# A change to a kernel

A Trainium2 kernel in raw Bass. Each change is traced through the code before it is run; then its result is given, and at the end why.

## The inputs

From the reference program:

~~~python
kernel_name = 'mk_sandwich_d1_jaxref_r8_c48d06'
~~~

The reference program's inputs, by name, type and shape:

~~~text
L0_attn_x: float32 [8, 256, 512]
L0_attn_Win: float32 [64, 512]
L0_attn_bin: float32 [64]
L0_attn_ln1_w: float32 [4, 64]
L0_attn_ln1_b: float32 [4, 64]
L0_attn_phz_re: float32 [4, 64]
L0_attn_phz_im: float32 [4, 64]
L0_attn_lc_re: float32 [4, 64]
L0_attn_lc_im: float32 [4, 64]
L0_attn_sc_lin: float32 [4, 64]
L0_attn_ln2_w: float32 [4, 64]
L0_attn_ln2_b: float32 [4, 64]
L0_attn_W1: float32 [4, 256, 64]
L0_attn_b1: float32 [4, 256]
L0_attn_W2: float32 [4, 64, 256]
L0_attn_b2: float32 [4, 64]
L0_attn_lnl_w: float32 [64]
L0_attn_lnl_b: float32 [64]
L0_attn_Wout: float32 [512, 64]
L0_attn_bout: float32 [512]
L0_ffn_Wq: float32 [64, 512]
L0_ffn_Wr: float32 [48, 64]
L0_ffn_aux_keys: float32 [128, 64]
L0_ffn_aux_values: float32 [128, 512]
L0_ffn_Wvd: float32 [32, 512]
L0_ffn_Wvu: float32 [512, 32]
L0_ffn_Wu1: float32 [128, 512]
L0_ffn_bu1: float32 [128]
L0_ffn_Wu2: float32 [1, 128]
L0_ffn_bu2: float32 [1]
L0_ffn_gate_w1: float32 []
L0_ffn_gate_bias: float32 []
L0_ffn_log_rel: float32 [128]
~~~

## The kernel

This version passes the check below. Parts that the changes do not touch are left out, as marked.

~~~python
from contextlib import ExitStack
import numpy as np
from concourse import mybir
ALU = mybir.AluOpType
ACT = mybir.ActivationFunctionType
AX = mybir.AxisListType
F32, BF16 = mybir.dt.float32, mybir.dt.bfloat16
P = 128
DEPTH, DIM, DFF, VOCAB = 4, 64, 256, 512
SEQS, LEN = 8, 256
TOK = SEQS * LEN
TILES = TOK // P
GT = 4
GROUPS = TILES // GT
GW = GT * P
# ... lines 16 to 21 left out
VC = VOCAB // P
BOT, RDIM, NSLOT, VB, UH = 64, 48, 128, 32, 128
EPS = 1e-5
# ... lines 25 to 27 left out
UNITS = DEPTH * GROUPS
ZD = DIM + 1
MA, MQ, MU = ZD + UH + BOT, ZD + UH, ZD
MW = ZD + UH + BOT + VB
AW = MW - ZD
SW = 2 * NSLOT
CH = {n: i * DEPTH for i, n in enumerate(["re", "im", "lre", "lim", "scl", "w", "b"])}
# ... lines 35 to 54 left out
PAIRS = TILES // 2
ROWS = 3 * 32
def build(nc, x, xT, win, binb, ch, c64, w1d, w2n, b1, b2b, late, mraw, kd, wr, woutb, srow, out):
    with ExitStack() as ctx:
        def sb(name, shape, dtype=F32):
            return ctx.enter_context(nc.sbuf_tensor(name, shape, dtype))
        def sem(name):
            return ctx.enter_context(nc.semaphore(name))
        X = sb("X", [P, TILES, VOCAB])
        XT = sb("XT", [P, GROUPS, VC, GW])
        T = XT[:, 0:2].rearrange("p g c t -> p (g c t)").rearrange("p (t n) -> p t n", t=TILES)
        Q = XT[:, 2, 0:2].rearrange("p c t -> p (c t)").rearrange("p (k n) -> p k n", k=PAIRS)
        AY = XT[:, 2, 2:4].rearrange("p c t -> p (c t)").rearrange("p (t n) -> p t n", t=TILES)
        ident = sb("ident", [P, P])
        ones = sb("ones", [P, P])
# ... lines 70 to 94 left out
        M = sb("M", [P, VC, MW])
# ... lines 96 to 120 left out
        F = sb("F", [P, TILES, P])
        XA = sb("XA", [P, TILES, MW])
# ... lines 123 to 135 stand in the diff
        DQ = sb("DQ", [P, 2, 2, 2 * VB])
        JX = XA[:, TILES - 2:TILES, :].rearrange("p t n -> p (t n)")[:, 0:VOCAB]
        MF = wcc
# ... lines 139 to 147 left out
        pst = ctx.enter_context(nc.psum_tensor("bank", [P, 8, 512], F32))
        bank = [pst[:, i, :] for i in range(8)]
        T1B, T2B = bank[0], bank[1]
        LB = T2B
# ... lines 152 to 159 left out
        SB = bank[2:6]
        EB, YB = bank[0], bank[1][:, 0:4 * VB]
        OB = bank[6:8]
# ... lines 163 to 167 left out
        pool_step = sem("pool_step")
# ... lines 169 to 172 left out
        lt_ready, bp_mm, bp_read, cs_mm, cs_read, m_done, mf_set, mf_done, zm_eps = (sem(n) for n in (
            "lt_ready", "bp_mm", "bp_read", "cs_mm", "cs_read", "m_done", "mf_set", "mf_done", "zm_eps"))
        xa_mm, xa_read = sem("xa_mm"), sem("xa_read")
# ... lines 176 to 178 left out
        x_mean, x_sq, w2_mm, w2_read = sem("x_mean"), sem("x_sq"), sem("w2_mm"), sem("w2_read")
        x_stats, x_ve, x_rstd, bn_done, h0_mm, h0_done = (sem(n) for n in (
            "x_stats", "x_ve", "x_rstd", "bn_done", "h0_mm", "h0_done"))
        sq1, ss1, rs1, z1, t1, y1, u1, v1, w1, a1 = (sem(n + "1") for n in (
            "squared", "sumsq", "rstd", "z", "turned", "y", "u", "v", "w", "h_added"))
        sq2, ss2, rs2, z2, t2, e2, f2, g2, a2 = (sem(n + "2") for n in (
            "squared", "sumsq", "rstd", "z", "turned", "z_out", "hidden", "silu", "h_added"))
        gr_mm, gr_prod, gr_c, oc_done, rho_done, v1_step, v1_ve, r1_ready = (sem(n) for n in (
            "gr_mm", "gr_prod", "gr_c", "oc_done", "rho_done", "v1_step", "v1_ve", "r1_ready"))
# ... lines 188 to 197 stand in the diff
            "f_done", "f_tr", "ft_ready", "o_mm", "out_ready", "s_out"))
        def c6c(name, a=0, b=None):
            lo, hi = C64[name]
            return c6[:, lo + a:(hi if b is None else lo + b)]
        def ltc(name):
            return lt[:, LATE[name][0]:LATE[name][1]]
        def chc(name):
            return chp[:, CH[name]:CH[name] + DEPTH]
        def rows(ap, n, w):
            return ap.unsqueeze(2).to_broadcast([ap.shape[0], n, w])
# ... lines 208 to 214 left out
        T2 = cvst[:, :, T20:T20 + LEN // 2]
        both = cvst[:, :, TA0 + 1:TA0 + 1 + 2 * LEN].rearrange("p l (a n) -> p l a n", a=2)
# ... lines 217 to 229 stand in the diff
        @block.sync
        def _(sp):
# ... lines 232 to 256 left out
        def _(pool):
# ... lines 258 to 264 left out
            pool.affine_select(out=ident[:, :], in_=ident[:, :], compare_op=ALU.not_equal, fill=1.0, base=0,
                               pattern=[[-1, P]], channel_multiplier=1).then_inc(pool_step, 1)
            pool.affine_select(out=centre[:, :], in_=centre[:, :], compare_op=ALU.not_equal, fill=1.0 - 1.0 / DIM,
                               base=0, pattern=[[-1, DIM]], channel_multiplier=1).then_inc(pool_step, 1)
            pool.wait_ge(pool_step, 8)
            pool.affine_select(out=centre[:, :], in_=centre[:, :], compare_op=ALU.not_equal, fill=1.0 - 1.0 / DIM,
# ... lines 271 to 276 stand in the diff
            pool.tensor_tensor(pol[:, 7, :], pol[:, 6, :], nhalf[:, 0:DEPTH], ALU.pow).then_inc(polar_inv, 1)
            def input_rstd(g):
# ... lines 279 to 288 left out
            def norm(u, summed, done):
                g = u % GROUPS
                pool.wait_ge(summed, u + 1)
                pool.tensor_tensor(RS[:, g, :], SS[:, g, :], nhalf[:, :], ALU.pow).then_inc(done, 1)
            def step(s):
# ... lines 294 to 308 left out
            def cross(g):
# ... lines 310 to 316 left out
            def rho(g):
                pool.wait_ge(oc_done, g + 1)
                pool.tensor_tensor(RHO[:, g * GT:(g + 1) * GT], OC[:, g, 0, :], nhalf[:, :], ALU.pow) \
                    .then_inc(rho_done, 1)
            def first_rstd(g):
                pool.wait_ge(v1_ve, g + 1)
                pool.tensor_tensor(R1X[:, g * GT:(g + 1) * GT], VV[:, 2, g * GT:(g + 1) * GT], nhalf[:, :],
                                   ALU.pow).then_inc(r1_ready, 1)
            pool.wait_ge(polar_inv, 1)
            input_rstd(0)
            pool.tensor_scalar(NXM[:, 0:GT], MV[:, :, 0], -float(VOCAB) ** -0.5, 0.0, ALU.mult, ALU.add) \
# ... lines 328 to 369 stand in the diff
                link(pool.tensor_tensor(w, gs, XQ[:, a:b, 1], ALU.mult))
                link(pool.tensor_tensor(w, w, XQ[:, a:b, 0], ALU.add))
# ... lines 372 to 382 stand in the diff
            act.wait_ge(s_ch, 16)
            for L in range(DEPTH):
                act.activation(cvst[:, L, MX0:MX0 + DIM], centre[:, :], ACT.Copy,
                               scale=chp[:, CH["scl"] + L:CH["scl"] + L + 1])
            act.activation(cvst[:, :, LW0], chc("w"), ACT.Copy)
            act.activation(cvst[:, :, LB0], chc("b"), ACT.Copy).then_inc(cv_store, 1)
# ... lines 389 to 403 left out
            def mix_rows():
                act.wait_ge(bp_mm, 1)
                act.activation(M[:, :, 0:ZD], LB[:, 0:VC * ZD].rearrange("p (c d) -> p c d", c=VC),
                               ACT.Copy).then_inc(bp_read, 1)
            def column_means():
                act.wait_ge(cs_mm, 1)
# ... lines 410 to 416 stand in the diff
                act.activation(NXM[:, a:b], HK[g].rearrange("p (j d) -> p j d", j=GT)[:, :, DIM], ACT.Copy,
                               scale=-float(VOCAB) ** -0.5).then_inc(x_mean, 1)
# ... lines 419 to 451 left out
            def square(u, ready, done):
                g = u % GROUPS
                if ready is not None:
                    act.wait_ge(*ready)
                act.activation(SQ[:, g, :, 0:DIM], H[g], ACT.Square, scale=float(DIM) ** -0.5).then_inc(done, 1)
# ... lines 457 to 461 left out
            def last_z(u):
                act.wait_ge(t1, u + 1)
                act.wait_ge(u1, UNITS)
                act.activation(ZL[:, u % GROUPS, :], T1B[0:ZD, :], ACT.Copy).then_inc(y1, 1)
            def z_out(u):
                L = u // GROUPS
# ... lines 468 to 470 left out
                act.activation(Z2[:, u % GROUPS, :], T2B[:, 0:HW], ACT.Identity, scale=w1r[:, W1W + L:W1W + L + 1],
                               bias=w1r[:, W1B + L:W1B + L + 1]).then_inc(e2, 1)
            def silu2(u, a):
                g, L = u % GROUPS, u // GROUPS
                act.wait_ge(f2, u + 1)
                act.activation(HD[:, u % 2, a, :].rearrange("p (h n) -> p h n", h=2), FB[a], ACT.Silu,
                               bias=b1r[:, 2 * L + a:2 * L + a + 1]).then_inc(g2, 1)
# ... lines 478 to 490 stand in the diff
                    z_out(s - 2)
                if 0 <= s - 1 < UNITS:
                    square(s - 1, (a1, s), sq2)
                if ffn:
                    silu2(s - 2, 0)
# ... lines 496 to 503 stand in the diff
                if t == 0:
                    act.wait_ge(xa_mm, 3 * GT)
                act.activation(Q[:, t // 2, (t % 2) * BOT:(t % 2 + 1) * BOT], T[:, t, UH:UH + BOT], ACT.Copy, scale=R1X[:, t:t + 1]).then_inc(q_done, 1)
            def gelu(p):
                act.wait_ge(u_done, 2 * p + 2)
                act.activation(T[:, 2 * p:2 * p + 2, 0:UH], T[:, 2 * p:2 * p + 2, 0:UH],
                               ACT.Gelu_apprx_tanh).then_inc(gelu_done, 1)
            def qt_out(p):
                act.wait_ge(q_tr, p + 1)
                act.activation(QT[:, p, :], QB[p % 2][:, 0:P], ACT.Copy).then_inc(qt_done, 1)
            def exps(k):
# ... lines 515 to 521 left out
            def e_out(k):
                act.wait_ge(e_tr, k + 1)
                if k >= 2:
                    act.wait_ge(y_mm, 2 * k - 2)
                act.activation(ET[:, k % 2, :], EB[:, 0:2 * P], ACT.Copy).then_inc(et_ready, 1)
            def y_out(k):
                act.wait_ge(y_mm, 2 * k + 2)
                act.activation(AY[:, 2 * k:2 * k + 2, VB:2 * VB],
                               YB.rearrange("p (t n) -> p t n", t=2)[:, :, 0:VB], ACT.Copy).then_inc(y_read, 1)
            def f_out(k):
                act.wait_ge(f_tr, k + 1)
# ... lines 533 to 567 stand in the diff
            def link(ins):
                chain[0] += 1
                ins.then_inc(dve_step, 1)
                dve.wait_ge(dve_step, chain[0])
# ... lines 572 to 689 left out
            def sum_squares(u, squared, done):
                g = u % GROUPS
                dve.wait_ge(squared, u + 1)
                dve.tensor_reduce(SS[:, g, :], SQ[:, g, :, :], AX.X, ALU.add).then_inc(done, 1)
# ... lines 694 to 700 left out
            def scale(u, ready, done):
                g = u % GROUPS
                dve.wait_ge(ready, u + 1)
                dve.tensor_tensor(by_tile(Z[:, g, 0:HC]), H[g], rows(RS[:, g, :], GT, DIM), ALU.mult).then_inc(done, 1)
            def scale_last(u):
                g = u % GROUPS
                dve.wait_ge(rs1, u + 1)
                if u == UNITS:
                    dve.wait_ge(pool_zero, 2)
                dve.tensor_tensor(F[:, g * GT:(g + 1) * GT, 0:DIM], H[g], rows(RS[:, g, :], GT, DIM),
                                  ALU.mult).then_inc(z1, 1)
# ... lines 712 to 733 left out
            def step(s):
# ... lines 735 to 762 left out
                if s < UNITS:
                    modulate(s)
                if conv:
# ... lines 766 to 778 stand in the diff
                                  ALU.add).then_inc(oc_done, 1)
            def first_variance(g):
                tiles = slice(g * GT, (g + 1) * GT)
                dve.wait_ge(rho_done, g + 1)
                dve.scalar_tensor_tensor(out=VV[:, 0, tiles], in0=RHO[:, tiles], scalar=-0.5 * EPS * VOCAB * VOCAB,
                                         in1=OC[:, g, 1, :], op0=ALU.mult, op1=ALU.add).then_inc(v1_step, 1)
# ... lines 785 to 790 left out
            def project(p):
                for t in (2 * p, 2 * p + 1):
                    dve.wait_ge(am_mm, 2 * p + 2)
                    dve.wait_ge(rho_done, t // GT + 1)
                    dve.scalar_tensor_tensor(out=T[:, t, 0:AW], in0=AB[t // GT][:, t % 2, 0:AW], scalar=RHO[:, t:t + 1],
                                             in1=XA[:, t, ZD:MW], op0=ALU.mult, op1=ALU.add).then_inc(t_done, 1)
            def unscore(p):
# ... lines 798 to 802 left out
            def learned(p):
# ... lines 804 to 809 left out
            def select(k):
                bank = [SB[k % 2 * 2 + j] for j in range(2)]
# ... lines 812 to 822 left out
                for j in range(2):
                    t = 2 * k + j
                    dve.wait_ge(top_marked, t + 1)
                    dve.scalar_tensor_tensor(out=AM[:, t, :], in0=REP[:, t % 4, :], scalar=SHIFT,
                                             in1=bank[j][:, NSLOT:SW], op0=ALU.add, op1=ALU.min).then_inc(sc_read, 1)
# ... lines 828 to 831 left out
            input_stats(0)
# ... lines 833 to 902 stand in the diff
                dve.wait_ge(a_scaled, k // 2 + 1)
# ... lines 904 to 907 left out
                dve.reciprocal(RES[:, a:b], ES[:, a:b]).then_inc(es_inv, 1)
                dve.wait_ge(dots_in, k + 1)
                dve.tensor_reduce(XQ[:, a:b, :], DQ[:, k % 2].rearrange("p t (i d) -> p t i d", i=2), AX.X,
                                  ALU.add).then_inc(dots_done, 1)
# ... lines 912 to 966 stand in the diff
            pe.wait_ge(win_ready, 1)
            for c in range(VC):
                last = pe.matmul(WMB[:, 0:DIM], ones[:, :], winc[:, c, :], start=(c == 0), stop=(c == VC - 1))
            last.then_inc(win_mean, 1)
            def setup_ffn():
# ... lines 972 to 977 left out
            def mix_columns():
# ... lines 979 to 984 left out
            def column_sums():
                pe.wait_ge(bp_read, 1)
# ... lines 987 to 1002 stand in the diff
                pe.wait_ge(late_read, LATE_OUTS[i - 1]) if i >= 1 else pe.wait_ge(xa_read, x_seen(LATE0))
# ... lines 1004 to 1039 left out
            def turn1(u):
# ... lines 1041 to 1050 left out
            def mix_in(u):
# ... lines 1052 to 1054 left out
                    pe.wait_ge(cv_store, 1)
                for j in range(GT):
# ... lines 1057 to 1071 stand in the diff
            def hidden(u):
                g, L = u % GROUPS, u // GROUPS
                pe.wait_ge(e2, u + 1)
# ... lines 1075 to 1080 stand in the diff
                    for h in range(2):
                        last = pe.matmul(FB[a][:, h, :],
# ... lines 1083 to 1085 left out
            def project(u):
# ... lines 1087 to 1098 left out
                last.then_inc(a2, 1)
            def step(s):
                ffn = 0 <= s - 2 < UNITS
                turn1(s)
# ... lines 1103 to 1109 stand in the diff
                    first_h(2)
                    first_h(3)
                if ffn:
                    hidden(s - 2)
# ... lines 1114 to 1120 stand in the diff
                pe.wait_ge(y1, UNITS + g + 1)
                pe.wait_ge(z1, UNITS + g + 1)
# ... lines 1123 to 1126 left out
            def mixed(p):
# ... lines 1128 to 1134 left out
            def turn_q(p):
# ... lines 1136 to 1138 left out
                else:
                    pe.wait_ge(g2, 2 * UNITS)
                pe.transpose(QB[p % 2][:, 0:P], Q[:, p, :], ident[:, :]).then_inc(q_tr, 1)
            def scores(k):
                pe.wait_ge(qt_done, k + 1)
# ... lines 1144 to 1171 stand in the diff
            def memory(k):
                pe.wait_ge(et_ready, k + 1)
# ... lines 1174 to 1180 stand in the diff
            def turn_f(k, after):
                i = min(i for i in range(len(BATCHES)) if 2 * k + 2 <= BATCHES[i][1])
                pe.wait_ge(f_done, i + 1)
                pe.wait_ge(et_ready, after)
# ... lines 1185 to 1189 left out
            def output(t):
                pe.wait_ge(ft_ready, t // 2 + 1)
                if t >= 2:
# ... lines 1193 to 1224 stand in the diff
    from concourse.bass_utils import run_bass_kernel_spmd
    a = {k.split("_", 2)[2] if k.startswith("L0_attn_") else k[7:]: np.asarray(v) for k, v in inputs.items()}
# ... lines 1227 to 1259 left out
~~~

## The check

Each version is built for the chip and then run in the instruction-level simulator with its race detector on. The run must end, and the outputs must be finite and agree with the reference within bounds. A version can fail by a data race, a semaphore race, a deadlock, NaN or inf, wrong values, a read of memory that it has not written, or a refusal by the build. The simulator fills memory that was never written with NaN and refuses most reads of bytes that still belong to an earlier tile. The race detector takes semaphore waits and drains, with what follows from them, as order. Queue order serves between TensorE's matmuls and transposes, except in the row-tile case below; on another engine it does not order a compute instruction's write after an earlier compute instruction's read, whatever the distance. It also counts as data races, when nothing orders them, two engines on one PSUM bank and 32-partition quadrant, reads included; two matmuls from different row tiles of one tiling mode into one bank and quadrant; and two Pool instructions in which different Q7 cores both read or both write the same 16 partitions, the cores being counted from each operand's start partition. A wait on an engine's compute instruction covers its earlier compute instructions. Most reads of SBUF or PSUM bytes last written under another tensor's name are refused, padding included.

## Change 1, to the kernel above

~~~diff
--- before.py
+++ after.py
@@ -123,13 +123,16 @@
         HD = sb("HD", [P, 2, 2, GW])
         BN = sb("BN", [P, GT, 6])
         MV = sb("MV", [P, GT, 2])
-        NXM, VX, RX, R1X, LRN, NMX, ES, RES, R16, K2P = (sb(n, [P, TILES]) for n in (
-            "NXM", "VX", "RX", "R1X", "LRN", "NMX", "ES", "RES", "R16", "K2P"))
+        NXM, VX, RX, R1X, LRN, NMX, ES, RES, K2P = (sb(n, [P, TILES]) for n in (
+            "NXM", "VX", "RX", "R1X", "LRN", "NMX", "ES", "RES", "K2P"))
         OC = sb("OC", [P, GROUPS, 2, GT])
-        RHO = sb("RHO", [P, TILES])
         VV = sb("VV", [P, 3, TILES])
         XQ = sb("XQ", [P, TILES, 2])
-        GX = sb("GX", [P, 10, TILES])
+        GX = sb("GX", [P, 8, TILES])
+        C1 = sb("C1", [P, 3, TILES])
+        C2 = sb("C2", [P, 3, TILES])
+        RHO = C2[:, 1, :]
+        minus = sb("minus", [P, TILES])
         M8 = sb("M8", [P, 2, 8])
         GA = sb("GA", [P, 24, TILES])
         gsum = sb("gsum", [P, 4])
@@ -188,10 +191,10 @@
         am_mm, t_done, u_done, q_done, q_tr, qt_done, s_mm, gelu_done, lrn_done = (sem(n) for n in (
             "am_mm", "t_done", "u_done", "q_done", "q_tr", "qt_done", "s_mm", "gelu_done", "lrn_done"))
         top_found, top_marked, sc_read, am_max = (sem(n) for n in ("top_found", "top_marked", "sc_read", "am_max"))
-        ga_step, var_ready, ln_in, ln_out, gsum_in, gsum_mm, gsum_read, sig_in, sig_out, gate_in, gate_out = (
-            sem(n) for n in ("ga_step", "var_ready", "ln_in", "ln_out", "gsum_in", "gsum_mm", "gsum_read", "sig_in",
+        ga_step, ln_in, ln_out, gsum_in, gsum_mm, gsum_read, sig_in, sig_out, gate_in, gate_out = (
+            sem(n) for n in ("ga_step", "ln_in", "ln_out", "gsum_in", "gsum_mm", "gsum_read", "sig_in",
                              "sig_out", "gate_in", "gate_out"))
-        gate_done, k2_done, a_scaled = sem("gate_done"), sem("k2_done"), sem("a_scaled")
+        gsum_done, k2_done, a_scaled, mean_in = sem("gsum_done"), sem("k2_done"), sem("a_scaled"), sem("mean_in")
         e_ready, e_tr, et_ready, y_mm, y_read, dots_in, dots_done, es_inv, gx_step, mix_ready = (sem(n) for n in (
             "e_ready", "e_tr", "et_ready", "y_mm", "y_read", "dots_in", "dots_done", "es_inv", "gx_step", "mix_ready"))
         f_done, f_tr, ft_ready, o_mm, out_ready, s_out = (sem(n) for n in (
@@ -217,13 +220,9 @@
         STEPS = UNITS + GROUPS
         LATE0, LATES = 4, 5
         LATE_OUTS = (2, 4, 5, 7, 8)
-        XSTEP = {1: (0, 1), 2: (2, 3), 3: (4,), 16: (5,), 17: (6, 7, 8),
-                 18: (9, 10, 11), 19: (12, 13, 14, 15)}
-        SELS = PAIRS
-        BATCHES = ((0, 4), (4, 8), (8, 12), (12, 14), (14, 16))
-        LAST = [e // 2 - 1 for _, e in BATCHES]
-        MIXLAG = 3
-        FIN = {4: (0,), 5: (1,), 6: (2,), 7: (3,), 8: (4,), 9: (5, 6), 10: (7,)}
+        XSTEP = {1: (0, 1, 2), 2: (3,), 3: (4,), 9: (5,), 10: (6,), 11: (7,), 12: (8,), 13: (9,), 14: (10,), 15: (11,)}
+        XBANK = {1: bank[6], 2: bank[7]}
+        BATCHES = ((0, 4), (4, 8), (8, 12), (12, 16))
         def x_seen(s):
             return sum(len(v) for k, v in XSTEP.items() if k < s)
         block = ctx.enter_context(nc.Block())
@@ -271,6 +270,9 @@
                                base=-DIM, pattern=[[-1, DIM]], channel_multiplier=1).then_inc(pool_step, 1)
             pool.wait_ge(pool_step, 9)
             pool.memset(F[:, :, DIM:96], 0.0).then_inc(pool_zero, 1)
+            pool.memset(C2[:, 0, :], 1.0).then_inc(pool_step, 1)
+            pool.memset(C2[:, 2, :], 0.0).then_inc(pool_step, 1)
+            pool.memset(minus[:, :], -1.0).then_inc(pool_step, 1)
             pool.wait_ge(pool_zero, 1)
             pool.memset(F[:, :, DIM], 1.0).then_inc(pool_zero, 1)
             pool.wait_ge(polar_q, 1)
@@ -328,42 +330,68 @@
                 .then_inc(x_mean, 1)
             centre_m(0)
             centre_m(1)
-            for s in range(STEPS):
-                step(s)
-                if s == 3:
-                    pool.wait_ge(h0_mm, GROUPS)
-                    pool.memset(MF[:, :, ZD:96], 0.0).then_inc(mf_set, 1)
-                    pool.wait_ge(mf_set, 1)
-                    pool.memset(MF[:, :, ZD], float(VOCAB) ** -0.5).then_inc(mf_set, 1)
-                g = s - UNITS - 1
-                if g >= 0:
-                    cross(g)
-                    if g >= 1:
-                        first_rstd(g - 1)
-                    rho(g)
-            cross(3)
-            first_rstd(2)
-            rho(3)
-            first_rstd(3)
-            pool.wait_ge(r1_ready, GROUPS)
-            pool.tensor_scalar(R16[:, :], R1X[:, :], 16.0, 0.0, ALU.mult, ALU.add).then_inc(k2_done, 1)
-            pool.wait_ge(var_ready, 1)
-            pool.tensor_scalar(K2P[:, :], GA[:, 1, :], 256.0, 256.0 * EPS, ALU.mult, ALU.add).then_inc(k2_done, 1)
-            for g in range(GROUPS):
+            def carried(g):
                 pool.wait_ge(t_done, (g + 1) * GT)
+                pool.wait_ge(r1_ready, g + 1)
                 if g == 0:
                     pool.wait_ge(xa_mm, 3 * GT)
                 pool.tensor_tensor(AY[:, g * GT:(g + 1) * GT, 0:VB], T[:, g * GT:(g + 1) * GT, UH + BOT:AW],
                                    rows(R1X[:, g * GT:(g + 1) * GT], GT, VB), ALU.mult).then_inc(a_scaled, 1)
-            pool.wait_ge(k2_done, 2)
-            pool.wait_ge(gate_done, 1)
             chain = [0]
             def link(ins):
                 chain[0] += 1
                 ins.then_inc(gx_step, 1)
                 pool.wait_ge(gx_step, chain[0])
-            for a, b in BATCHES:
-                gs, w, zr, rr, al, fo, yg = (GX[:, i, a:b] for i in range(7))
+            def gate_variance():
+                pool.wait_ge(r1_ready, GROUPS)
+                link(pool.tensor_tensor(GA[:, 0, :], R1X[:, :], R1X[:, :], ALU.mult))
+                link(pool.tensor_scalar(GA[:, 1, :], GA[:, 0, :], -EPS, 1.0, ALU.mult, ALU.add))
+                pool.tensor_scalar(GA[:, 2, :], GA[:, 1, :], 1.0, 1.0, ALU.mult, ALU.add).then_inc(ln_in, 1)
+            def mix_constants():
+                link(pool.tensor_scalar(C1[:, 0, :], R1X[:, :], 16.0, 0.0, ALU.mult, ALU.add))
+                pool.tensor_tensor(C1[:, 1, :], C1[:, 0, :], RHO, ALU.mult).then_inc(k2_done, 1)
+                pool.tensor_scalar(K2P[:, :], GA[:, 1, :], 256.0, 256.0 * EPS, ALU.mult, ALU.add).then_inc(k2_done, 1)
+                link(pool.tensor_tensor(GA[:, 21, :].rearrange("p (g j) -> p g j", g=GROUPS), OC[:, :, 0, :],
+                                        RHO.rearrange("p (g j) -> p g j", g=GROUPS), ALU.mult))
+                pool.tensor_tensor(F[:, :, ZD], NXM[:, :], GA[:, 21, :], ALU.mult).then_inc(k2_done, 1)
+                pool.tensor_scalar(F[:, :, ZD + 1], NXM[:, :], -1.0, 0.0, ALU.mult, ALU.add).then_inc(k2_done, 1)
+            def gate_log():
+                pool.wait_ge(ln_in, 1)
+                link(pool.tensor_scalar(GA[:, 4, :], GA[:, 2, :], 1.0, 1.0, ALU.subtract, ALU.mult))
+                link(pool.tensor_scalar(GA[:, 5, :], GA[:, 4, :], 0.0, 1.0, ALU.is_equal, ALU.mult))
+                link(pool.tensor_tensor(GA[:, 6, :], GA[:, 4, :], GA[:, 5, :], ALU.add))
+                link(pool.tensor_tensor(GA[:, 7, :], GA[:, 6, :], minus[:, :], ALU.pow))
+                link(pool.tensor_tensor(GA[:, 10, :], GA[:, 1, :], GA[:, 7, :], ALU.mult))
+                link(pool.tensor_tensor(GA[:, 11, :], GA[:, 5, :], GA[:, 1, :], ALU.mult))
+            def gate_sum():
+                pool.wait_ge(ln_out, 1)
+                link(pool.tensor_tensor(GA[:, 12, :], GA[:, 3, :], GA[:, 10, :], ALU.mult))
+                pool.tensor_tensor(GA[:, 13, :], GA[:, 12, :], GA[:, 11, :], ALU.add).then_inc(mean_in, 1)
+            def gate_learned():
+                pool.wait_ge(lrn_done, TILES)
+                pool.tensor_scalar(GA[:, 8, :], LRN[:, :], ltc("bu2"), -80.0, ALU.add, ALU.max).then_inc(sig_in, 1)
+            def gate_level():
+                pool.wait_ge(sig_out, 1)
+                link(pool.tensor_scalar(GA[:, 17, :], GA[:, 9, :], 1.0, 0.4, ALU.add, ALU.mult))
+                link(pool.tensor_tensor(GA[:, 18, :], GA[:, 17, :], minus[:, :], ALU.pow))
+                pool.wait_ge(gsum_done, 1)
+                link(pool.tensor_tensor(GA[:, 19, :], GA[:, 18, :], GA[:, 14, :], ALU.add))
+                link(pool.tensor_scalar(GA[:, 20, :], GA[:, 19, :], 0.0, 5.0, ALU.max, ALU.min))
+                link(pool.tensor_scalar(GA[:, 21, :], GA[:, 20, :], 0.5, 1.0 / 1.5, ALU.subtract, ALU.mult))
+                link(pool.tensor_scalar(GA[:, 22, :], GA[:, 21, :], 0.0, 1.0, ALU.max, ALU.min))
+                link(pool.tensor_scalar(GA[:, 23, :], GA[:, 22, :], ltc("gw"), ltc("gb"), ALU.mult, ALU.add))
+                pool.tensor_scalar(GA[:, 15, :], GA[:, 23, :], -80.0, 80.0, ALU.max, ALU.min).then_inc(gate_in, 1)
+            def gate():
+                pool.wait_ge(gate_out, 1)
+                link(pool.tensor_scalar(GA[:, 16, :], GA[:, 16, :], 1.0, 1.0, ALU.mult, ALU.add))
+                link(pool.tensor_tensor(GA[:, 19, :], GA[:, 16, :], minus[:, :], ALU.pow))
+                link(pool.tensor_scalar(GA[:, 20, :], GA[:, 19, :], 0.05, 1.0, ALU.is_ge, ALU.mult))
+                link(pool.tensor_tensor(GA[:, 4, :], GA[:, 20, :], GA[:, 19, :], ALU.mult))
+            def mix(i):
+                a, b = BATCHES[i]
+                gs, w, zr, out = C1[:, 2, a:b], GX[:, 0, a:b], GX[:, 1, a:b], GX[:, 5:8, a:b]
+                if i == 0:
+                    pool.wait_ge(k2_done, 4)
                 pool.wait_ge(dots_done, b // 2)
                 pool.wait_ge(es_inv, b // 2)
                 link(pool.tensor_tensor(gs, RES[:, a:b], GA[:, 4, a:b], ALU.mult))
@@ -372,11 +400,45 @@
                 link(pool.tensor_tensor(w, w, gs, ALU.mult))
                 link(pool.tensor_tensor(w, w, K2P[:, a:b], ALU.add))
                 link(pool.tensor_tensor(zr, w, nhalf[:, 0:b - a], ALU.pow))
-                pool.tensor_tensor(yg, zr, gs, ALU.mult)
-                link(pool.tensor_tensor(rr, zr, R16[:, a:b], ALU.mult))
-                pool.tensor_tensor(F[:, a:b, ZD], rr, NXM[:, a:b], ALU.mult)
-                link(pool.tensor_scalar(al, rr, 1.0, 1.0, ALU.mult, ALU.add))
-                pool.tensor_tensor(fo, al, RHO[:, a:b], ALU.mult).then_inc(mix_ready, 1)
+                link(pool.tensor_tensor(GX[:, 2:5, a:b], C1[:, :, a:b], zr.unsqueeze(1).to_broadcast([P, 3, b - a]),
+                                        ALU.mult))
+                pool.tensor_tensor(out, GX[:, 2:5, a:b], C2[:, :, a:b], ALU.add).then_inc(mix_ready, 1)
+            for s in range(UNITS + 1):
+                step(s)
+                if s == 3:
+                    pool.wait_ge(h0_mm, GROUPS)
+                    pool.memset(MF[:, :, ZD:96], 0.0).then_inc(mf_set, 1)
+                    pool.wait_ge(mf_set, 1)
+                    pool.memset(MF[:, :, ZD:ZD + 2], float(VOCAB) ** -0.5).then_inc(mf_set, 1)
+            cross(0)
+            cross(1)
+            rho(0)
+            first_rstd(0)
+            norm(UNITS + 2, ss1, rs1)
+            carried(0)
+            rho(1)
+            cross(2)
+            first_rstd(1)
+            rho(2)
+            norm(UNITS + 3, ss1, rs1)
+            first_rstd(2)
+            cross(3)
+            rho(3)
+            carried(1)
+            carried(2)
+            first_rstd(3)
+            gate_variance()
+            gate_log()
+            mix_constants()
+            gate_sum()
+            gate_learned()
+            gate_level()
+            gate()
+            mix(0)
+            mix(1)
+            carried(3)
+            mix(2)
+            mix(3)
         @block.scalar
         def _(act):
             act.wait_ge(pool_step, 9)
@@ -410,7 +472,7 @@
                 act.activation(CSUM[:, :], LB[:, 0:MW], ACT.Copy, scale=-1.0 / VOCAB).then_inc(cs_read, 1)
             def x_out(t):
                 act.wait_ge(xa_mm, t + 1)
-                act.activation(XA[:, t, :], LB[:, 0:MW], ACT.Copy).then_inc(xa_read, 1)
+                act.activation(XA[:, t, :], XBANK.get(t, LB)[:, 0:MW], ACT.Copy).then_inc(xa_read, 1)
             def input_squares(g):
                 a, b = g * GT, (g + 1) * GT
                 act.wait_ge(h0_mm, g + 1)
@@ -478,13 +540,21 @@
             def step(s):
                 if s < GROUPS:
                     square(s, (h0_done, s + 1), sq1)
+                if s == 2:
+                    x_out(0)
                 if s + 1 < GROUPS:
                     input_squares(s + 1)
+                if s == 2:
+                    x_out(1)
+                    x_out(2)
                 ffn = 0 <= s - 2 < UNITS
                 if s < UNITS:
                     silu1(s)
                 else:
                     last_z(s)
+                if s >= 3:
+                    for t in XSTEP.get(s - 1, ()):
+                        x_out(t)
                 if GROUPS <= s + 1 < STEPS:
                     square(s + 1, (a2, s - GROUPS + 2), sq1)
                 if ffn:
@@ -496,8 +566,6 @@
                     silu2(s - 2, 1)
                 if 0 <= s - LATE0 < LATES:
                     setup_late(s - LATE0)
-                for t in XSTEP.get(s, ()):
-                    x_out(t)
             def scaled(t):
                 act.wait_ge(t_done, t + 1)
                 act.wait_ge(r1_ready, t // GT + 1)
@@ -533,35 +601,100 @@
                 if k >= 2:
                     act.wait_ge(o_mm, 2 * k - 2)
                 act.activation(FT[:, k % 2, :], EB[:, 0:2 * P], ACT.Copy).then_inc(ft_ready, 1)
-            for s in range(STEPS):
-                if s == 0:
-                    mix_rows()
-                    column_means()
+            def log_variance():
+                act.wait_ge(ln_in, 1)
+                act.activation(GA[:, 3, :], GA[:, 2, :], ACT.Ln).then_inc(ln_out, 1)
+            def learned_exp():
+                act.wait_ge(sig_in, 1)
+                act.activation(GA[:, 9, :], GA[:, 8, :], ACT.Exp, scale=-1.0).then_inc(sig_out, 1)
+            def gate_exp():
+                act.wait_ge(gate_in, 1)
+                act.activation(GA[:, 16, :], GA[:, 15, :], ACT.Exp, scale=-1.0).then_inc(gate_out, 1)
+            mix_rows()
+            column_means()
+            for s in range(UNITS + 1):
                 step(s)
                 if s == 0:
                     ffn_out()
-            for p in range(PAIRS):
-                scaled(2 * p)
-                scaled(2 * p + 1)
-                gelu(p)
-                if p >= 1:
-                    qt_out(p - 1)
-            qt_out(PAIRS - 1)
-            act.wait_ge(ln_in, 1)
-            act.activation(GA[:, 3, :], GA[:, 2, :], ACT.Ln).then_inc(ln_out, 1)
-            for k in range(SELS + MIXLAG):
-                if k < SELS:
-                    exps(k)
-                    e_out(k)
-                    y_out(k)
-                if k == 1:
-                    act.wait_ge(sig_in, 1)
-                    act.activation(GA[:, 9, :], GA[:, 8, :], ACT.Exp, scale=-1.0).then_inc(sig_out, 1)
-                if k == 2:
-                    act.wait_ge(gate_in, 1)
-                    act.activation(GA[:, 16, :], GA[:, 15, :], ACT.Exp, scale=-1.0).then_inc(gate_out, 1)
-                for p in FIN.get(k, ()):
-                    f_out(p)
+            last_z(UNITS + 1)
+            square(UNITS + 2, (a2, UNITS - 1), sq1)
+            z_out(UNITS - 1)
+            silu2(UNITS - 1, 0)
+            silu2(UNITS - 1, 1)
+            last_z(UNITS + 2)
+            scaled(0)
+            scaled(1)
+            x_out(12)
+            scaled(2)
+            scaled(3)
+            square(UNITS + 3, (a2, UNITS), sq1)
+            gelu(0)
+            x_out(13)
+            scaled(4)
+            scaled(5)
+            gelu(1)
+            qt_out(0)
+            x_out(14)
+            scaled(6)
+            scaled(7)
+            gelu(2)
+            gelu(3)
+            last_z(UNITS + 3)
+            x_out(15)
+            scaled(8)
+            scaled(9)
+            gelu(4)
+            qt_out(1)
+            qt_out(2)
+            scaled(10)
+            scaled(11)
+            qt_out(3)
+            gelu(5)
+            scaled(12)
+            scaled(13)
+            qt_out(4)
+            gelu(6)
+            qt_out(5)
+            gelu(7)
+            log_variance()
+            exps(0)
+            exps(1)
+            learned_exp()
+            e_out(0)
+            exps(2)
+            y_out(0)
+            e_out(1)
+            gate_exp()
+            qt_out(6)
+            scaled(14)
+            scaled(15)
+            y_out(1)
+            e_out(2)
+            exps(3)
+            qt_out(7)
+            y_out(2)
+            exps(4)
+            e_out(3)
+            y_out(3)
+            e_out(4)
+            f_out(0)
+            y_out(4)
+            exps(5)
+            f_out(1)
+            exps(6)
+            e_out(5)
+            f_out(2)
+            y_out(5)
+            e_out(6)
+            exps(7)
+            y_out(6)
+            e_out(7)
+            f_out(3)
+            y_out(7)
+            f_out(4)
+            f_out(5)
+            f_out(6)
+            f_out(7)
         @block.vector
         def _(dve):
             chain = [0]
@@ -766,13 +899,16 @@
                     sum_squares(s - 1, sq2, ss2)
                 if s == LATE0 + 2:
                     score_rows()
-            def gram(g):
+            def gram_products(g):
                 tiles = slice(g * GT, (g + 1) * GT)
+                if g >= 1:
+                    dve.wait_ge(oc_done, g)
                 dve.wait_ge(gr_mm, g + 1)
                 dve.wait_ge(z1, UNITS + g + 1)
                 dve.tensor_tensor(DT[:, 0, :].rearrange("p (j d) -> p j d", j=GT),
                                   GB[g][:, 0:GT * ZD].rearrange("p (j d) -> p j d", j=GT), F[:, tiles, 0:ZD],
                                   ALU.mult).then_inc(gr_prod, 1)
+            def gram_sums(g):
                 dve.wait_ge(gr_prod, g + 1)
                 dve.wait_ge(gr_c, g + 1)
                 dve.tensor_reduce(OC[:, g, :, :], DT[:, :, :].rearrange("p a (j d) -> p a j d", j=GT), AX.X,
@@ -833,70 +969,28 @@
             for k in range(4):
                 table_level(k, 0, DEPTH)
             first_h(0)
-            for s in range(STEPS):
+            for s in range(UNITS + 1):
                 step(s)
                 if s == LATE0 + 3:
                     dve.wait_ge(late_read, LATE_OUTS[2])
                     dve.tensor_scalar(ZM[DIM:ZD, DIM:ZD], ZM[DIM:ZD, DIM:ZD], float(VOCAB) ** 2 * EPS, None,
                                       ALU.add).then_inc(zm_eps, 1)
-                g = s - UNITS - 1
-                if g >= 1:
-                    first_variance(g - 1)
-                if g >= 0:
-                    gram(g)
-                if g >= 1:
-                    project(g - 1)
             steps = [0]
             def gstep(ins):
                 steps[0] += 1
                 ins.then_inc(ga_step, 1)
                 dve.wait_ge(ga_step, steps[0])
-            def gate_variance():
-                dve.wait_ge(r1_ready, GROUPS)
-                gstep(dve.tensor_tensor(GA[:, 0, :], R1X[:, :], R1X[:, :], ALU.mult))
-                dve.tensor_scalar(GA[:, 1, :], GA[:, 0, :], -EPS, 1.0, ALU.mult, ALU.add).then_inc(var_ready, 1)
-                dve.wait_ge(var_ready, 1)
-                dve.tensor_scalar(GA[:, 2, :], GA[:, 1, :], 1.0, None, ALU.add).then_inc(ln_in, 1)
-                dve.wait_ge(ln_in, 1)
-                gstep(dve.tensor_scalar(GA[:, 4, :], GA[:, 2, :], 1.0, None, ALU.subtract))
-                gstep(dve.tensor_scalar(GA[:, 5, :], GA[:, 4, :], 0.0, None, ALU.is_equal))
-                gstep(dve.tensor_tensor(GA[:, 6, :], GA[:, 4, :], GA[:, 5, :], ALU.add))
-                dve.tensor_tensor(GA[:, 11, :], GA[:, 5, :], GA[:, 1, :], ALU.mult)
-                gstep(dve.reciprocal(GA[:, 7, :], GA[:, 6, :]))
-                gstep(dve.tensor_tensor(GA[:, 10, :], GA[:, 7, :], GA[:, 1, :], ALU.mult))
             def gate_sum():
-                dve.wait_ge(ln_out, 1)
-                gstep(dve.tensor_tensor(GA[:, 12, :], GA[:, 3, :], GA[:, 10, :], ALU.mult))
-                gstep(dve.tensor_tensor(GA[:, 13, :], GA[:, 12, :], GA[:, 11, :], ALU.add))
+                dve.wait_ge(mean_in, 1)
                 dve.tensor_reduce(gsum[:, 0:1], GA[:, 13, :], AX.X, ALU.add).then_inc(gsum_in, 1)
-            def gate_learned():
-                dve.wait_ge(lrn_done, TILES)
-                dve.tensor_scalar(GA[:, 8, :], LRN[:, :], ltc("bu2"), -80.0, ALU.add, ALU.max).then_inc(sig_in, 1)
             def gate_mean():
                 dve.wait_ge(gsum_mm, 1)
-                dve.tensor_scalar(gsum[:, 1:2], OB[1][:, 0:1], 1.0 / TOK, 1e-6, ALU.mult, ALU.add) \
+                dve.tensor_scalar(gsum[:, 1:2], bank[1][:, VOCAB - 1:VOCAB], 1.0 / TOK, 1e-6, ALU.mult, ALU.add) \
                     .then_inc(gsum_read, 1)
                 dve.wait_ge(gsum_read, 1)
                 gstep(dve.reciprocal(gsum[:, 2:3], gsum[:, 1:2]))
-                gstep(dve.tensor_scalar(GA[:, 14, :], GA[:, 13, :], gsum[:, 2:3], 0.5, ALU.mult, ALU.mult))
-            def gate_level():
-                dve.wait_ge(sig_out, 1)
-                gstep(dve.tensor_scalar(GA[:, 17, :], GA[:, 9, :], 1.0, None, ALU.add))
-                gstep(dve.reciprocal(GA[:, 18, :], GA[:, 17, :]))
-                gstep(dve.scalar_tensor_tensor(out=GA[:, 19, :], in0=GA[:, 18, :], scalar=2.5, in1=GA[:, 14, :],
-                                               op0=ALU.mult, op1=ALU.add))
-                gstep(dve.tensor_scalar(GA[:, 20, :], GA[:, 19, :], 0.0, 5.0, ALU.max, ALU.min))
-                gstep(dve.tensor_scalar(GA[:, 21, :], GA[:, 20, :], 0.5, 1.0 / 1.5, ALU.subtract, ALU.mult))
-                gstep(dve.tensor_scalar(GA[:, 22, :], GA[:, 21, :], 0.0, 1.0, ALU.max, ALU.min))
-                gstep(dve.tensor_scalar(GA[:, 23, :], GA[:, 22, :], ltc("gw"), ltc("gb"), ALU.mult, ALU.add))
-                dve.tensor_scalar(GA[:, 15, :], GA[:, 23, :], -80.0, None, ALU.max).then_inc(gate_in, 1)
-            def gate():
-                dve.wait_ge(gate_out, 1)
-                gstep(dve.tensor_scalar(GA[:, 0, :], GA[:, 16, :], 1.0, None, ALU.add))
-                gstep(dve.reciprocal(GA[:, 19, :], GA[:, 0, :]))
-                dve.wait_ge(k2_done, 2)
-                dve.scalar_tensor_tensor(out=GA[:, 4, :], in0=GA[:, 19, :], scalar=0.05, in1=GA[:, 19, :],
-                                         op0=ALU.is_ge, op1=ALU.mult).then_inc(gate_done, 1)
+                dve.tensor_scalar(GA[:, 14, :], GA[:, 13, :], gsum[:, 2:3], 0.5, ALU.mult,
+                                  ALU.mult).then_inc(gsum_done, 1)
             def dots(k):
                 a, b = 2 * k, 2 * k + 2
                 dve.wait_ge(y_read, k + 1)
@@ -912,55 +1006,93 @@
             def factors(i):
                 a, b = BATCHES[i]
                 dve.wait_ge(mix_ready, i + 1)
-                dve.tensor_tensor(F[:, a:b, 0:ZD], F[:, a:b, 0:ZD], rows(GX[:, 5, a:b], b - a, ZD), ALU.mult)
-                dve.tensor_tensor(F[:, a:b, 96:P], AY[:, a:b, VB:2 * VB], rows(GX[:, 6, a:b], b - a, VB),
+                dve.tensor_tensor(F[:, a:b, 0:ZD + 1], F[:, a:b, 0:ZD + 1], rows(GX[:, 6, a:b], b - a, ZD + 1), ALU.mult)
+                dve.tensor_tensor(F[:, a:b, 96:P], AY[:, a:b, VB:2 * VB], rows(GX[:, 7, a:b], b - a, VB),
                                   ALU.mult).then_inc(f_done, 1)
             def finish(t):
                 dve.wait_ge(o_mm, t + 1)
-                dve.scalar_tensor_tensor(out=X[:, t, :], in0=X[:, t, :], scalar=GX[:, 4, t:t + 1], in1=OB[t % 2][:, :],
+                dve.scalar_tensor_tensor(out=X[:, t, :], in0=X[:, t, :], scalar=GX[:, 5, t:t + 1], in1=OB[t % 2][:, :],
                                          op0=ALU.mult, op1=ALU.add).then_inc(out_ready, 1)
+            scale_last(UNITS + 1)
+            scale(UNITS - 1, rs2, z2)
+            gram_products(0)
+            gram_sums(0)
+            gram_products(1)
+            first_variance(0)
+            project(0)
+            gram_sums(1)
+            sum_squares(UNITS + 2, sq1, ss1)
+            scale_last(UNITS + 2)
+            project(1)
+            first_variance(1)
+            project(2)
+            unscore(0)
+            gram_products(2)
+            sum_squares(UNITS + 3, sq1, ss1)
+            gram_sums(2)
+            learned(0)
+            project(3)
+            unscore(1)
+            scale_last(UNITS + 3)
+            unscore(2)
             first_variance(2)
-            gram(3)
-            unscore(0)
-            project(2)
-            unscore(1)
-            project(3)
-            unscore(2)
+            unscore(3)
             project(4)
-            unscore(3)
+            unscore(4)
+            learned(1)
+            learned(2)
+            learned(3)
+            gram_products(3)
+            gram_sums(3)
+            select(0)
+            project(5)
+            project(6)
             first_variance(3)
-            project(5)
-            unscore(4)
-            gate_variance()
-            project(6)
             unscore(5)
             project(7)
             unscore(6)
             unscore(7)
-            for k in range(SELS + MIXLAG):
-                if k < SELS:
-                    select(k)
-                for i in range(len(BATCHES)):
-                    if LAST[i] + MIXLAG == k:
-                        factors(i)
-                if k == 0:
-                    for p in range(5):
-                        learned(p)
-                if k == 1:
-                    for p in range(5, PAIRS):
-                        learned(p)
-                    gate_learned()
-                    gate_sum()
-                if k == 2:
-                    gate_mean()
-                    gate_level()
-                if 0 <= k - 1 < SELS:
-                    dots(k - 1)
-                if k == 2:
-                    gate()
-                for p in FIN.get(k, ()):
-                    finish(2 * p)
-                    finish(2 * p + 1)
+            select(1)
+            learned(4)
+            learned(5)
+            learned(6)
+            learned(7)
+            gate_sum()
+            select(2)
+            gate_mean()
+            select(3)
+            dots(0)
+            select(4)
+            dots(1)
+            select(5)
+            dots(2)
+            factors(0)
+            dots(3)
+            select(6)
+            dots(4)
+            finish(0)
+            finish(1)
+            factors(1)
+            finish(2)
+            select(7)
+            dots(5)
+            finish(3)
+            finish(4)
+            dots(6)
+            finish(5)
+            factors(2)
+            dots(7)
+            finish(6)
+            finish(7)
+            finish(8)
+            factors(3)
+            finish(9)
+            finish(10)
+            finish(11)
+            finish(12)
+            finish(13)
+            finish(14)
+            finish(15)
         @block.tensor
         def _(pe):
             pe.wait_ge(pool_step, 9)
@@ -987,16 +1119,19 @@
                 for c in range(VC):
                     last = pe.matmul(LB[:, 0:MW], ones[:, :], M[:, c, :], start=(c == 0), stop=(c == VC - 1))
                 last.then_inc(cs_mm, 1)
-            def project_x(t, s):
+            def project_x(t):
                 pe.wait_ge(m_done, VC)
-                pe.wait_ge(cs_read, 1)
-                if t >= 1:
+                if t == 0:
+                    pe.wait_ge(cs_read, 1)
+                elif t in XBANK:
+                    pe.wait_ge(w2_read, 2)
+                else:
                     pe.wait_ge(xa_read, t)
-                if s > LATE0:
+                if t > 4:
                     pe.wait_ge(late_read, LATE_OUTS[LATES - 1])
                 g, j = t // GT, t % GT
                 for c in range(VC):
-                    last = pe.matmul(LB[:, 0:MW], XT[:, g, c, j * P:(j + 1) * P], M[:, c, :], start=(c == 0),
+                    last = pe.matmul(XBANK.get(t, LB)[:, 0:MW], XT[:, g, c, j * P:(j + 1) * P], M[:, c, :], start=(c == 0),
                                      stop=(c == VC - 1))
                 last.then_inc(xa_mm, 1)
             def setup_late(i):
@@ -1057,15 +1192,15 @@
                     last = pe.matmul(HK[g][:, j * P:(j + 1) * P], U[:, g, j * P:(j + 1) * P],
                                      cvst[:, L, MX0:MX0 + P], start=False, stop=True, skip_group_check=True)
                 last.then_inc(a1, 1)
-            def turn2(u):
+            def turn2(u, tiles):
                 g = u % GROUPS
                 pe.wait_ge(z2, u + 1)
                 if u >= 1:
                     pe.wait_ge(e2, u)
                 if 0 <= u + 1 - LATE0 < LATES:
                     pe.wait_ge(late_read, LATE_OUTS[u + 1 - LATE0])
-                if x_seen(u + 2):
-                    pe.wait_ge(xa_read, x_seen(u + 2))
+                if tiles:
+                    pe.wait_ge(xa_read, tiles)
                 for i in range(2):
                     last = pe.transpose(T2B[:, i * P:(i + 1) * P], Z[:, g, i * P:(i + 1) * P], ident[:, :])
                 last.then_inc(t2, 1)
@@ -1075,6 +1210,7 @@
                 if u == 0:
                     pe.wait_ge(s_w1, 32)
                     pe.wait_ge(w2_read, 2)
+                    pe.wait_ge(xa_read, 3)
                 if u >= 1:
                     pe.wait_ge(g2, 2 * u)
                 for a in range(2):
@@ -1103,7 +1239,7 @@
                 if 0 <= s - 3 < UNITS:
                     project(s - 3)
                 if ffn:
-                    turn2(s - 2)
+                    turn2(s - 2, 1 if s == 2 else x_seen(s))
                 if 0 <= s - 1 < UNITS:
                     mix_in(s - 1)
                 if s == 0:
@@ -1114,7 +1250,7 @@
                 if 0 <= s - LATE0 < LATES:
                     setup_late(s - LATE0)
                 for t in XSTEP.get(s, ()):
-                    project_x(t, s)
+                    project_x(t)
             def gram(g):
                 if g == 0:
                     pe.wait_ge(zm_eps, 1)
@@ -1144,28 +1280,21 @@
                 if k >= 2:
                     pe.wait_ge(sc_read, 2 * k - 2)
                 else:
-                    pe.wait_ge(t_done, TILES)
+                    pe.wait_ge(t_done, (k + 1) * 2 * GT)
                     pe.wait_ge(rows_done, 1)
                 for j in range(2):
                     pe.matmul(SB[k % 2 * 2 + j][:, 0:SW], pick[:, :], SWB[:, :], start=True, stop=False)
                 for j in range(2):
                     pe.matmul(SB[k % 2 * 2 + j][:, 0:SW], QT[j * BOT:(j + 1) * BOT, k, :],
                               KB2[j * BOT:(j + 1) * BOT, :], start=False, stop=True).then_inc(s_mm, 1)
-            first_h(0)
-            mix_columns()
-            setup_ffn()
-            column_sums()
-            first_h(1)
-            for s in range(STEPS):
-                step(s)
-                if s >= UNITS:
-                    gram(s - UNITS)
-                if s >= UNITS + 2:
-                    mixed(s - UNITS - 2)
-            def turn_e(k):
+            def turn_e(k, turned):
                 pe.wait_ge(e_ready, 2 * k + 2)
                 if k == 0:
                     pe.wait_ge(y1, STEPS)
+                else:
+                    pe.wait_ge(et_ready, k)
+                if turned:
+                    pe.wait_ge(ft_ready, turned)
                 for j in range(2):
                     last = pe.transpose(EB[:, j * P:(j + 1) * P], E_[:, k % 2, j * P:(j + 1) * P], ident[:, :])
                 last.then_inc(e_tr, 1)
@@ -1174,7 +1303,7 @@
                 if k >= 1:
                     pe.wait_ge(dots_in, k)
                 else:
-                    pe.wait_ge(xa_read, TILES)
+                    pe.wait_ge(gsum_read, 1)
                 for j in range(2):
                     pe.matmul(YB[:, j * 2 * VB:(j + 1) * 2 * VB], ET[:, k % 2, j * P:(j + 1) * P], VPG[:, :], start=True,
                               stop=True).then_inc(y_mm, 1)
@@ -1193,32 +1322,100 @@
                     pe.wait_ge(out_ready, t - 1)
                 else:
                     pe.wait_ge(qt_done, PAIRS)
-                    pe.wait_ge(gsum_read, 1)
                 pe.matmul(OB[t % 2][:, :], FT[:, t // 2 % 2, (t % 2) * P:(t % 2 + 1) * P], FM[:, :], start=True,
                           stop=True).then_inc(o_mm, 1)
             def mean_sum():
                 pe.wait_ge(gsum_in, 1)
-                pe.wait_ge(qt_done, PAIRS)
-                pe.matmul(OB[1][:, 0:1], ones[:, :], gsum[:, 0:1], start=True, stop=True).then_inc(gsum_mm, 1)
+                pe.wait_ge(xa_read, TILES)
+                pe.wait_ge(e2, UNITS)
+                pe.matmul(bank[1][:, VOCAB - 1:VOCAB], ones[:, :], gsum[:, 0:1], start=True, stop=True).then_inc(gsum_mm, 1)
+            first_h(0)
+            mix_columns()
+            setup_ffn()
+            column_sums()
+            first_h(1)
+            for s in range(UNITS + 1):
+                step(s)
+            gram(0)
+            turn1(UNITS + 1)
+            project(UNITS - 2)
+            gram(1)
+            turn2(UNITS - 1, 3 * GT)
+            mixed(0)
+            hidden(UNITS - 1)
+            mixed(1)
+            project_x(12)
             mixed(2)
-            for p in range(PAIRS):
-                if p + 3 < PAIRS:
-                    mixed(p + 3)
-                turn_q(p)
+            turn1(UNITS + 2)
+            project(UNITS - 1)
+            gram(2)
+            project_x(13)
+            turn_q(0)
+            mixed(3)
+            project_x(14)
+            mixed(4)
+            turn1(UNITS + 3)
+            project_x(15)
+            gram(3)
+            turn_q(1)
             scores(0)
+            turn_q(2)
+            mixed(5)
+            mixed(6)
+            turn_q(3)
+            turn_q(4)
+            mixed(7)
+            turn_q(5)
             scores(1)
-            for k in range(SELS + MIXLAG):
-                if k < SELS:
-                    turn_e(k)
-                    memory(k)
-                    if k + 2 < SELS:
-                        scores(k + 2)
-                if k == 1:
-                    mean_sum()
-                for p in FIN.get(k, ()):
-                    turn_f(p, min(k + 1, SELS))
-                    output(2 * p)
-                    output(2 * p + 1)
+            scores(2)
+            scores(3)
+            mean_sum()
+            turn_e(0, 0)
+            turn_q(6)
+            scores(4)
+            memory(0)
+            turn_e(1, 0)
+            scores(5)
+            memory(1)
+            turn_e(2, 0)
+            turn_q(7)
+            memory(2)
+            scores(6)
+            turn_e(3, 0)
+            scores(7)
+            memory(3)
+            turn_e(4, 0)
+            turn_f(0, 5)
+            memory(4)
+            turn_f(1, 5)
+            output(0)
+            output(1)
+            turn_e(5, 2)
+            output(2)
+            memory(5)
+            turn_f(2, 6)
+            turn_e(6, 3)
+            output(3)
+            output(4)
+            turn_f(3, 7)
+            memory(6)
+            turn_e(7, 4)
+            output(5)
+            memory(7)
+            output(6)
+            turn_f(4, 8)
+            output(7)
+            output(8)
+            turn_f(5, 8)
+            output(9)
+            output(10)
+            turn_f(6, 8)
+            output(11)
+            output(12)
+            turn_f(7, 8)
+            output(13)
+            output(14)
+            output(15)
 def kernel(**inputs):
     import concourse.bacc as bacc
     from concourse import mybir as _mybir
~~~

### Trace

1. Hunks in order.
 - Buffers: R16 goes; RHO becomes row 1 of C2. C1, C2 and `minus` are new; GX shrinks to 8 rows.
 - Semaphores: var_ready and gate_done go; gsum_done and mean_in arrive.
 - Tables: XSTEP is respread, XBANK sends tiles 1 and 2 to banks 6 and 7, and BATCHES has four entries.
 - Pool: new memsets; the gate arithmetic moves here; the tail is written out.
 - ACT: x_out moves within `step`; the tail is a flat list.
 - DVE: gram is split, factors and finish take new GX rows, and the tail is flat.
 - PE: project_x, turn2, hidden, turn_e, memory and mean_sum get new waits; the tail is flat.

2. Is each new Pool name written before it is read? C2 rows 0 and 2 and `minus` are memset after `pool.wait_ge(pool_step, 9)`, so the waits for 9 cannot be met by increments 10 to 12. C2 row 1 is filled by `rho(g)`. C1 row 0 is linked, row 1 is covered by `pool.wait_ge(k2_done, 4)` (four increments are present), and row 2 is `gs`, linked. GX rows 5 to 7 are C1·zr+C2, giving al, al·RHO and gs·zr. These are the rows that finish and factors read. SBUF growth is a few hundred bytes.

3. Does the value still match? F column 65 is NXM·OC0·RHO and column 66 is -NXM. Factors multiplies columns 0 to 65 by al·RHO. With RHO = OC0^-0.5, column 65 becomes NXM·al, and adding -NXM gives NXM·(al-1), the former rr·NXM. MF now holds the constant in rows' columns 65 and 66. The algebra agrees.

4. Do early x tiles collide in PSUM? At PE step 1, project_x(0) uses bank 1 after cs_read 1, and tiles 1 and 2 use banks 6 and 7 after w2_read 2. ACT step 2 reads all three. turn2(0, 1) waits for xa_read 1, and hidden(0) for xa_read 3. project_x(3) in step 2 follows hidden(0), whose `pe.wait_ge(e2, u + 1)` means bank 1 has been read. Step 3: turn2(1) waits for x_seen(3)=4, and ACT reaches x_out(3) before z_out(1). Step 16: x_seen(16)=12, and ACT does x_out(11) for XSTEP[15]. These orders close.

5. Tiles 12 to 15: is XA written before DVE project reads it? mixed(6) follows project_x(15) on PE, which waited for xa_read 15, and am_mm carries that to project(6). For project(7), tile 15 would be covered through turn_q(4) if its wait is on q_done, since scaled(8) follows x_out(15). The turn_q wait is left out, so that point stays unproved.

6. Bank 1 at the gate: mean_sum writes column 511 after xa_read 16 and e2 16; DVE reads it and increments gsum_read; memory(0) waits for gsum_read 1. No overlap remains there.

7. The first select trips: PE turn_e(0, 0) needs e_ready 2 from exps(0), and y1 at STEPS. Then turn_q(6), scores(4), memory(0). ACT has e_out(0), exps(2), y_out(0), e_out(1). y_out(0) needs y_mm 2 from memory(0), which needs et_ready 1 from e_out(0). e_out(1) needs e_tr 2 from turn_e(1), after memory(0). They advance. scores(6) needs sc_read 10 from select(4), which DVE reaches after dots(0), with y_read 1 already given.

8. The interleaved trips share bank 0 between E and F transposes, so turn_e carries a second argument: `if turned: pe.wait_ge(ft_ready, turned)`. ft_ready rises by one in each f_out, and e_tr by one in each turn_e. For each turn_e(k, n), f_out(n-1) must stand before e_out(k) on ACT, because e_out(k) begins with `act.wait_ge(e_tr, k + 1)`.
 - turn_e(5, 2): ACT has `f_out(1)`, exps(6), `e_out(5)`. f_out(1) is first; it advances.
 - turn_e(6, 3): ACT has `f_out(2)`, y_out(5), `e_out(6)`. It advances.
 - turn_e(7, 4): ACT has e_out(6), exps(7), y_out(6), `e_out(7)`, `f_out(3)`. Here f_out(3) comes after e_out(7).

9. Do other increments rescue the last case? After f_out(2), ft_ready is 3. PE runs turn_f(3, 7) once et_ready is 7, then memory(6), and stops at turn_e(7, 4) until ft_ready is 4. Only f_out(3) can raise it from 3 to 4. ACT finishes y_out(6) with y_mm 14 and stops at e_out(7) until e_tr is 8. Seven turn_e calls, k=0 to 6, have given e_tr 7; the eighth increment is on the transposes behind the PE wait. turn_f increments f_tr, not e_tr. ACT and PE are in-order streams, so neither passes its wait. Each is blocked by the other.

10. Can the run get that far? turn_f(3) needs f_done 2, from factors(1), which needs mix(1) and dots_done 4. dots(3) needs a_scaled 2, given before mix(0). Pool's carried(3) needs t_done 16, already given. output(4) needs out_ready 3, from finish(2) after factors(1). All are reachable, and even if something stalled earlier it would still be a stall.

11. Weighing: the cycle e_out(7) → e_tr 8 → turn_e(7, 4) → ft_ready 4 → f_out(3), queued behind e_out(7), holds on every schedule. No certain race or wrong value was found before it; the tile 15 ordering is only unproved. The forecast is a deadlock late in the output phase.

Verdict before the run: it deadlocks (chance of passing: 3 in 100).

### Result

The version deadlocked.

~~~text
DeadlockException: Deadlock detected!
simulate(): machine quiescent with 12 timeline(s) still parked — deadlock:
  Core 0: ACT waits for PE, PE waits for ACT.
  Core 0: ACT is stuck at I-884 (EventSemaphore, just before kernel.py:594): e_tr (Sem210) is 7 and must be >= 8. PE I-2803 (Matmult, kernel.py:1299) would add 1, but comes 1 instruction after I-2802, where PE is stuck.
  Core 0: PE is stuck at I-2802 (Matmult, kernel.py:1299): ft_ready (Sem221) is 3 and must be >= 4. ACT I-888 (Activation, kernel.py:603) would add 1, but comes 3 instructions after I-884, where ACT is stuck; 4 more instructions would add to it.
  Core 0: PL is stuck at I-378 (EventSemaphore, just before kernel.py:397): dots_done (Sem215) is 7 and must be >= 8. DVE I-1759 (TensorReduce, kernel.py:1004) would add 1, but comes 6 instructions after I-1749, where DVE is stuck.
  Core 0: DVE is stuck at I-1749 (TensorScalarPtr, kernel.py:1014): o_mm (Sem222) is 5 and must be >= 6. PE I-2806 (Matmult, kernel.py:1325) would add 1, but comes 3 instructions after I-2802, where PE is stuck; 1
~~~

## Trying a fix

Steps 8 and 9 found this fault: e_tr at 7 of 8 and ft_ready at 3 of 4 are e_out(7) and turn_e(7, 4). A repair must put f_out(3) first on ACT; lowering the PE wait would let bank 0 be overwritten unread.

~~~diff
--- before.py
+++ after.py
@@ -689,6 +689,6 @@
             exps(7)
             y_out(6)
+            f_out(3)
             e_out(7)
-            f_out(3)
             y_out(7)
             f_out(4)
~~~

f_out(3) needs f_tr 4 from turn_f(3, 7), and o_mm 4, while 5 is already reached. It raises ft_ready to 4, so turn_e(7, 4) and then e_out(7) run. Afterwards output(5) frees finish(5) and factors(2), memory(7) feeds y_out(7) and dots(7), and mix(3) frees factors(3); the remaining outputs close by count. The risk is a race or wrong value hidden by the stall, resting partly on left-out lines such as turn_f's waits. Chance of passing: 85 in 100.

The patched version passed the check.

The run confirms that the swap breaks the cycle and that no second stall, race or wrong value shows in this check; the patched version was not run on a chip. It cures the fault without a new wait and gives up none of the change: `turn_e(7, 4)` already required `f_out(3)` before `e_out(7)`. The try said that a repair must move `f_out(3)` on ACT, which is too strong. By the printed lines PE could be mended instead, with `turn_f(3, 8)` placed after `turn_e(7, 3)`; no run tested that.

## Why change 1 failed

The rule that decides comes from the code and the message: an engine cannot pass its own wait to reach a later increment. Before the change, one loop order protected these lines: in each trip PE turned E before F, ACT copied E before F, and `output` waited for `ft_ready` before the next trip. A chip would hang too (not run); the Trainium skill's page on debugging hangs names unsatisfiable semaphore waits as a cause.

The trace in hindsight. The forecast was right. Step 8 decided it by comparing, for each `turn_e(k, n)`, the place of `f_out(n-1)` with `e_out(k)` on ACT; step 9 closed the escape routes. Step 10's reachability holds: `output(4)` had issued, as `o_mm` 5 shows. Step 5 left tile 15 open because the wait in `turn_q` is not printed. This deadlock does not settle that doubt; the patched version keeps the same order there, and its simulator pass reports no race.

To carry over. When loops are unrolled into hand-ordered per-engine lists with a numeric wait argument, check for every call that the increment it needs is issued on the other engine before that engine's wait on this call's own result.
